# A change to a kernel

A Trainium2 kernel in Tile. Each change is traced through the code before it is run; then its result is given, and at the end why.

## The inputs

From the reference program:

~~~python
kernel_name = 'mk_recurrent_d1_jaxref_r8_0770d9'
_drawn_inputs = setup_inputs
def setup_inputs(seed: int=0):
    np.random.seed(seed)
    _w = jnp.asarray
    def _L0_attn_setup():
        import jax, jax.numpy as jnp
        import numpy as np
        K_FACTOR = 0.5
        key = jax.random.key(seed)
        k1, k2, k3, k4 = jax.random.split(key, 4)
        B, S, H, I = (1, 256, 512, 1376)
        x = jax.random.normal(k1, (B, S, H), dtype=jnp.float32)
        w_gate = jax.random.normal(k2, (I, H), dtype=jnp.float32) * 0.02
        w_up = jax.random.normal(k3, (I, H), dtype=jnp.float32) * 0.02
        w_down = jax.random.normal(k4, (H, I), dtype=jnp.float32) * 0.02
        return {'x': x, 'w_gate': w_gate, 'w_up': w_up, 'w_down': w_down}
    _L0_attn_in = _L0_attn_setup()
    def _L0_ffn_setup():
        import jax, jax.numpy as jnp
        import numpy as np
        DIM = 512
        INTER = 128
        E = 16
        GROUPS = 4
        LIM = 2
        K = 2
        SHARED_INTER = 2 * INTER
        SCALE = 1.0
        key = jax.random.key(seed)
        ks = jax.random.split(key, 16)
        def n(k, shape, s=0.02):
            return jax.random.normal(k, shape, jnp.float32) * s
        return {'x': jax.random.normal(ks[0], (1, 256, DIM), jnp.float32), 'router_w': n(ks[1], (DIM, E)), 'router_b': n(ks[2], (E,)), 'router_bias': n(ks[3], (E,), 1.0), 'ew1': n(ks[4], (E, DIM, INTER)), 'eb1': n(ks[5], (E, INTER)), 'ew2': n(ks[6], (E, DIM, INTER)), 'eb2': n(ks[7], (E, INTER)), 'ew3': n(ks[8], (E, INTER, DIM)), 'eb3': n(ks[9], (E, DIM)), 'sw1': n(ks[10], (DIM, SHARED_INTER)), 'sb1': n(ks[11], (SHARED_INTER,)), 'sw2': n(ks[12], (DIM, SHARED_INTER)), 'sb2': n(ks[13], (SHARED_INTER,)), 'sw3': n(ks[14], (SHARED_INTER, DIM)), 'sb3': n(ks[15], (DIM,))}
    _L0_ffn_in = _L0_ffn_setup()
    _d = {'L0_attn_x': _L0_attn_in['x'], 'L0_attn_w_gate': _L0_attn_in['w_gate'], 'L0_attn_w_up': _L0_attn_in['w_up'], 'L0_attn_w_down': _L0_attn_in['w_down'], 'L0_ffn_router_w': _L0_ffn_in['router_w'], 'L0_ffn_router_b': _L0_ffn_in['router_b'], 'L0_ffn_router_bias': _L0_ffn_in['router_bias'], 'L0_ffn_ew1': _L0_ffn_in['ew1'], 'L0_ffn_eb1': _L0_ffn_in['eb1'], 'L0_ffn_ew2': _L0_ffn_in['ew2'], 'L0_ffn_eb2': _L0_ffn_in['eb2'], 'L0_ffn_ew3': _L0_ffn_in['ew3'], 'L0_ffn_eb3': _L0_ffn_in['eb3'], 'L0_ffn_sw1': _L0_ffn_in['sw1'], 'L0_ffn_sb1': _L0_ffn_in['sb1'], 'L0_ffn_sw2': _L0_ffn_in['sw2'], 'L0_ffn_sb2': _L0_ffn_in['sb2'], 'L0_ffn_sw3': _L0_ffn_in['sw3'], 'L0_ffn_sb3': _L0_ffn_in['sb3']}
    _x0 = _d['L0_attn_x']
    _d['L0_attn_x'] = jax.random.normal(jax.random.fold_in(jax.random.key(seed), 1), (4, 256, 512), dtype=_x0.dtype)
    del _x0
    return _d
def setup_inputs(seed=0):
    import zlib
    import numpy as np
    out = dict(_drawn_inputs(seed))
    spreads = {}
    factors = {}
    for name, (base, spread) in spreads.items():
        noise = np.random.default_rng([zlib.crc32(name.encode()), seed]).standard_normal(out[name].shape)
        drawn = base * np.exp(spread * noise) if base else spread * noise
        out[name] = jnp.asarray(drawn.astype(out[name].dtype))
    for name, factor in factors.items():
        out[name] = (out[name] * factor).astype(out[name].dtype)
    return out
~~~

## The kernel

This version passes the check below.

~~~python
from contextlib import ExitStack
import concourse.bass as bass
import concourse.tile as tile
from concourse import mybir
from concourse.bass import ts
from concourse.masks import make_identity
from concourse._compat import with_exitstack
F32 = mybir.dt.float32
F16 = mybir.dt.float16
BF16 = mybir.dt.bfloat16
I32 = mybir.dt.int32
AF = mybir.ActivationFunctionType
ALU = mybir.AluOpType
AX = mybir.AxisListType
PSUM = bass.MemoryType.PSUM
DRAM = bass.MemoryType.DRAM
P = 128
H = 512
HC = H // P
I = 1376
IC = (I + P - 1) // P
K_DROP = I // 2
N_TOK = 1024
HALF = 512
TPH = HALF // P
E = 16
NG = 4
EPG = E // NG
NCH = E + 2
EPS = 1e-5
NEG = -3.0e38
COLS = [(0, 512), (512, 512), (1024, I - 1024)]
@with_exitstack
def swiglu_topk_gated_by_moe_kernel(
    ctx: ExitStack,
    tc: tile.TileContext,
    x: bass.AP,
    wg: bass.AP,
    wu: bass.AP,
    wd: bass.AP,
    wexp: bass.AP,
    bcols: bass.AP,
    b3: bass.AP,
    rw: bass.AP,
    rb: bass.AP,
    rbias: bass.AP,
    out: bass.AP,
):
    nc = tc.nc
    const = ctx.enter_context(tc.tile_pool(name="const", bufs=1))
    big = ctx.enter_context(tc.tile_pool(name="big", bufs=1))
    rows = ctx.enter_context(tc.tile_pool(name="rows", bufs=1))
    work = ctx.enter_context(tc.tile_pool(name="work", bufs=2))
    small = ctx.enter_context(tc.tile_pool(name="small", bufs=2))
    route = ctx.enter_context(tc.tile_pool(name="route", bufs=1))
    dram = ctx.enter_context(tc.tile_pool(name="dram", bufs=2, space=DRAM))
    ps = ctx.enter_context(tc.tile_pool(name="ps", bufs=4, space=PSUM))
    ps_y = ctx.enter_context(tc.tile_pool(name="ps_y", bufs=4, space=PSUM))
    def psum(name):
        return ps.tile([P, 512], F32, tag="mm", name=name)
    NT = N_TOK // P
    x_sb = big.tile([P, NT, H], F32, tag="x", name="x_sb")
    for t in range(NT):
        nc.sync.dma_start(x_sb[:, t, :], x[ts(t, P), :])
    wg_sb = big.tile([P, HC, I], F32, tag="wg", name="wg_sb")
    for c in range(HC):
        nc.sync.dma_start(wg_sb[:, c, :], wg[ts(c, P), :])
    rw_sb = const.tile([P, HC, E], F32, tag="rw", name="rw_sb")
    nc.gpsimd.dma_start(rw_sb, rw)
    rb_sb = const.tile([P, E], F32, tag="rb", name="rb_sb")
    nc.gpsimd.dma_start(rb_sb, rb.partition_broadcast(P))
    rbias_sb = const.tile([P, E], F32, tag="rbias", name="rbias_sb")
    nc.gpsimd.dma_start(rbias_sb, rbias.partition_broadcast(P))
    bcols_sb = const.tile([P, 2 * NCH], F32, tag="bcols", name="bcols_sb")
    nc.gpsimd.dma_start(bcols_sb, bcols)
    b3_sb = const.tile([E + 1, H], F32, tag="b3", name="b3_sb")
    nc.gpsimd.dma_start(b3_sb, b3)
    wu_sb = big.tile([P, HC, I], F32, tag="wu", name="wu_sb")
    wd_sb = big.tile([P, IC, H], F32, tag="wd", name="wd_sb")
    def load_down_weights():
        for c in range(HC):
            nc.gpsimd.dma_start(wu_sb[:, c, :], wu[ts(c, P), :])
        full = I // P
        nc.gpsimd.dma_start(
            wd_sb[:, :full, :], wd[: full * P, :].rearrange("(c p) h -> p c h", p=P)
        )
        nc.gpsimd.dma_start(wd_sb[: I - full * P, full, :], wd[full * P :, :])
    ident = const.tile([P, P], F32, tag="ident", name="ident")
    make_identity(nc, ident)
    eps_sb = const.tile([P, 1], F32, tag="eps", name="eps_sb")
    nc.vector.memset(eps_sb, EPS)
    order = const.tile([P, E], F32, tag="order", name="order")
    nc.gpsimd.iota(
        order, [[-1, E]], base=E, channel_multiplier=0, allow_small_or_imprecise_dtypes=True
    )
    ones = const.tile([P, I], BF16, tag="ones", name="ones")
    nc.gpsimd.memset(ones, 1.0)
    xnT = big.tile([P, HC, N_TOK], F32, tag="xnT", name="xnT")
    mv = const.tile([P, NT, 2], F32, tag="mv", name="mv")
    rstd = const.tile([P, NT], F32, tag="rstd", name="rstd")
    def layernorm(half):
        t0 = half * TPH
        for t in range(t0, t0 + TPH):
            st = small.tile([P, 6], F32, tag="st", name=f"st{t}")
            nc.vector.bn_stats(st, x_sb[:, t, :])
            nc.vector.bn_aggr(mv[:, t, :], st)
        r = rstd[:, t0 : t0 + TPH]
        var = mv[:, t0 : t0 + TPH, 1]
        ve = small.tile([P, TPH], F32, tag="ve", name=f"ve{half}")
        nc.vector.tensor_single_scalar(ve, var, EPS, ALU.add)
        sd = small.tile([P, TPH], F32, tag="sd", name=f"sd{half}")
        nc.scalar.activation(sd, var, AF.Sqrt, bias=eps_sb)
        r0 = small.tile([P, TPH], F32, tag="r0", name=f"r0_{half}")
        nc.vector.reciprocal(r0, sd)
        q = small.tile([P, TPH], F32, tag="q", name=f"q{half}")
        nc.vector.tensor_mul(q, r0, r0)
        nc.vector.tensor_mul(q, q, ve)
        nc.vector.tensor_scalar(q, q, -0.5, 1.5, ALU.mult, ALU.add)
        nc.vector.tensor_mul(r, r0, q)
        for t in range(t0, t0 + TPH):
            xn = work.tile([P, H], F32, tag="h", name=f"xn{t}", bufs=3)
            nc.vector.tensor_scalar(
                xn, x_sb[:, t, :], mv[:, t, 0:1], rstd[:, t : t + 1], ALU.subtract, ALU.mult
            )
            pt = psum(f"pt{t}")
            for c in range(HC):
                nc.tensor.transpose(pt[:, ts(c, P)], xn[:, ts(c, P)], ident)
            nc.scalar.copy(xnT[:, :, ts(t, P)], pt.rearrange("p (c n) -> p c n", c=HC))
    def bc(ap, n):
        return ap.unsqueeze(2).to_broadcast([P, TPH, n])
    def top2(v, n, tag):
        w = order[:, E - n :].unsqueeze(1).to_broadcast([P, TPH, n])
        marks = []
        for step in range(2):
            m = route.tile([P, TPH], F32, tag="tm", name=f"tm{tag}{step}")
            nc.vector.tensor_reduce(m, v, AX.X, ALU.max)
            pr = route.tile([P, TPH, n], F32, tag=f"pr{n}", name=f"pr{tag}{step}")
            nc.vector.tensor_tensor(pr, v, bc(m, n), ALU.is_equal)
            nc.vector.tensor_tensor(pr, pr, w, ALU.mult)
            f = route.tile([P, TPH], F32, tag="tf", name=f"tf{tag}{step}")
            nc.vector.tensor_reduce(f, pr, AX.X, ALU.max)
            oh = route.tile([P, TPH, n], F32, tag=f"oh{n}_{step}", name=f"oh{tag}{step}")
            nc.vector.tensor_tensor(oh, pr, bc(f, n), ALU.is_equal)
            marks.append(oh)
            if step == 0:
                v2 = route.tile([P, TPH, n], F32, tag=f"v2{n}", name=f"v2{tag}")
                nc.vector.scalar_tensor_tensor(v2, oh, NEG, v, ALU.mult, ALU.add)
                v = v2
        both = route.tile([P, TPH, n], F32, tag=f"both{n}", name=f"both{tag}")
        nc.vector.tensor_add(both, marks[0], marks[1])
        return both
    def router(half):
        t0 = half * TPH
        pl = psum(f"pl{half}")
        lv = pl[:, : TPH * E].rearrange("p (t e) -> p t e", t=TPH)
        for j in range(TPH):
            for c in range(HC):
                nc.tensor.matmul(
                    lv[:, j, :],
                    xnT[:, c, ts(t0 + j, P)],
                    rw_sb[:, c, :],
                    start=(c == 0),
                    stop=(c == HC - 1),
                )
        lg = route.tile([P, TPH, E], F32, tag="lg", name=f"lg{half}")
        nc.vector.tensor_tensor(
            lg, lv, rb_sb.unsqueeze(1).to_broadcast([P, TPH, E]), ALU.add
        )
        mx = route.tile([P, TPH], F32, tag="mx", name=f"mx{half}")
        nc.vector.tensor_reduce(mx, lg, AX.X, ALU.max)
        nc.vector.tensor_tensor(lg, lg, bc(mx, E), ALU.subtract)
        sc = route.tile([P, TPH, E], F32, tag="sc", name=f"sc{half}")
        nc.scalar.activation(sc, lg, AF.Exp)
        sm = route.tile([P, TPH], F32, tag="sm", name=f"sm{half}")
        nc.vector.tensor_reduce(sm, sc, AX.X, ALU.add)
        nc.vector.reciprocal(sm, sm)
        nc.vector.tensor_tensor(sc, sc, bc(sm, E), ALU.mult)
        nc.vector.tensor_tensor(
            sc, sc, rbias_sb.unsqueeze(1).to_broadcast([P, TPH, E]), ALU.add
        )
        gm = route.tile([P, TPH, NG], F32, tag="gm", name=f"gm{half}")
        nc.vector.tensor_reduce(
            gm, sc.rearrange("p t (g e) -> p t g e", g=NG), AX.X, ALU.max
        )
        keep = top2(gm, NG, f"g{half}")
        nc.vector.tensor_scalar(keep, keep, -1.0, -NEG, ALU.add, ALU.mult)
        mk = route.tile([P, TPH, E], F32, tag="mk", name=f"mk{half}")
        nc.vector.tensor_tensor(
            mk.rearrange("p t (g e) -> p (t g) e", g=NG),
            sc.rearrange("p t (g e) -> p (t g) e", g=NG),
            keep.rearrange("p t g -> p (t g)").unsqueeze(2).to_broadcast([P, TPH * NG, EPG]),
            ALU.add,
        )
        gate = top2(mk, E, f"e{half}")
        nc.vector.tensor_mul(gate, gate, sc)
        pg = psum(f"pg{half}")
        for j in range(TPH):
            nc.tensor.transpose(pg[:E, ts(j, P)], gate[:, j, :], ident)
        gT = small.tile([E + 1, HALF], F32, tag="gT", name=f"gT{half}")
        nc.vector.memset(gT, 1.0)
        nc.vector.tensor_copy(gT[:E, :], pg[:E, :])
        gd = dram.tile([E, HALF], F32, tag="gd", name=f"gd{half}")
        nc.sync.dma_start(gd, gT[:E, :])
        return gT, gd
    def gate_proj(t):
        s = rows.tile([P, I], F32, tag="s", name=f"s{t}", bufs=5)
        a = rows.tile([P, I], F32, tag="a", name=f"a{t}", bufs=4)
        for lo, n in COLS:
            pz = psum(f"pz{t}_{lo}")
            for c in range(HC):
                nc.tensor.matmul(
                    pz[:, :n],
                    xnT[:, c, ts(t, P)],
                    wg_sb[:, c, lo : lo + n],
                    start=(c == 0),
                    stop=(c == HC - 1),
                )
            nc.scalar.activation(s[:, lo : lo + n], pz[:, :n], AF.Silu)
        nc.vector.tensor_single_scalar(
            a.bitcast(I32), s.bitcast(I32), 0x7FFFFFFF, ALU.bitwise_and
        )
        return s, a
    class Search:
        def __init__(self, tiles, on_act, name):
            self.tiles, self.on_act, self.name = tiles, on_act, name
            self.cand = small.tile([P, len(tiles)], I32, tag=f"cand{on_act}", name=f"cand{name}")
            nc.vector.memset(self.cand.bitcast(F32), 2.0)
            self.bit = 30
        def count(self, i, cnt, c):
            junk = work.tile([P, I], BF16, tag="junk_d", name=f"jd{self.name}_{i}", bufs=1)
            nc.vector.tensor_scalar(
                junk, self.tiles[i], c, None, ALU.is_lt, ALU.add, accum_out=cnt
            )
        def step(self):
            b = self.bit
            if b < 0:
                return
            self.bit -= 1
            n = len(self.tiles)
            cnt = small.tile([P, n], F32, tag=f"cnt{self.on_act}", name=f"cnt{self.name}_{b}")
            cf = self.cand.bitcast(F32)
            for i in range(n):
                if self.on_act:
                    junk = work.tile([P, I], BF16, tag="junk_a", name=f"ja{self.name}_{b}_{i}", bufs=1)
                    nc.scalar.activation(
                        junk,
                        self.tiles[i],
                        AF.Sign,
                        bias=cf[:, i : i + 1],
                        scale=-1.0,
                        accum_out=cnt[:, i : i + 1],
                    )
                else:
                    self.count(i, cnt[:, i : i + 1], cf[:, i : i + 1])
            most = float(2 * (K_DROP - 1) - I if self.on_act else K_DROP - 1)
            flip = small.tile([P, n], I32, tag=f"flip{self.on_act}", name=f"flip{self.name}_{b}")
            nc.vector.tensor_scalar(flip, cnt, most, float(2**b), ALU.is_gt, ALU.mult)
            if b:
                nc.vector.scalar_tensor_tensor(
                    self.cand, flip, 1 << (b - 1), self.cand, ALU.bitwise_or, ALU.bitwise_xor
                )
            else:
                nc.vector.tensor_tensor(self.cand, self.cand, flip, ALU.bitwise_xor)
        def finish(self):
            while self.bit >= 0:
                self.step()
            n = len(self.tiles)
            if self.on_act:
                one = small.tile([P, n], I32, tag="one", name=f"one{self.name}")
                nc.vector.memset(one, 1)
                nxt = small.tile([P, n], I32, tag="nxt", name=f"nxt{self.name}")
                nc.vector.tensor_tensor(nxt, self.cand, one, ALU.add)
                cnt = small.tile([P, n], F32, tag="cntx", name=f"cntx{self.name}")
                for i in range(n):
                    self.count(i, cnt[:, i : i + 1], nxt.bitcast(F32)[:, i : i + 1])
                up = small.tile([P, n], I32, tag="up", name=f"up{self.name}")
                nc.vector.tensor_single_scalar(up, cnt, float(K_DROP - 1), ALU.is_le)
                nc.vector.tensor_tensor(self.cand, self.cand, up, ALU.add)
            return self.cand.bitcast(F32)
    def drop_smallest(t, s, a, thr):
        junk = work.tile([P, I], BF16, tag="junk_d", name=f"jl{t}", bufs=1)
        below = small.tile([P, 1], F32, tag="below", name=f"below{t}")
        nc.vector.tensor_scalar(junk, a, thr, None, ALU.is_lt, ALU.add, accum_out=below)
        nc.vector.tensor_single_scalar(below, below, float(-K_DROP), ALU.add)
        eq = work.tile([P, I], F16, tag="eq", name=f"eq{t}", bufs=1)
        nc.vector.tensor_scalar(eq, a, thr, None, ALU.is_equal)
        run = work.tile([P, I], F16, tag="run", name=f"run{t}", bufs=1)
        nc.vector.tensor_tensor_scan(run, ones, eq, below, ALU.mult, ALU.add)
        nc.vector.scalar_tensor_tensor(eq, run, 0.0, eq, ALU.is_gt, ALU.mult)
        nc.vector.scalar_tensor_tensor(run, a, thr, eq, ALU.is_gt, ALU.max)
        nc.gpsimd.tensor_tensor(s, s, run, ALU.mult)
    def load_expert(half, e):
        w = work.tile([P, 3 * H], F32, tag="wexp", name=f"wexp{half}_{e}")
        nc.sync.dma_start(w, wexp[e])
        return w
    def moe(half, gT, gd, each):
        cols = slice(half * HALF, (half + 1) * HALF)
        y = []
        for j in range(TPH):
            py = ps_y.tile([P, H], F32, tag="y", name=f"py{half}_{j}")
            nc.tensor.matmul(py, gT[:, ts(j, P)], b3_sb, start=True, stop=False)
            y.append(py)
        def up(e):
            w = load_expert(half, e)
            gb = None
            if e < E:
                gb = work.tile([P, HALF], F32, tag="gb", name=f"gb{half}_{e}", bufs=3)
                nc.sync.dma_start(gb, gd[e].partition_broadcast(P))
            pa, pb = psum(f"pa{half}_{e}"), psum(f"pb{half}_{e}")
            for k, pk in enumerate((pa, pb)):
                for c in range(HC):
                    nc.tensor.matmul(
                        pk,
                        w[:, k * H + c * P : k * H + (c + 1) * P],
                        xnT[:, c, cols],
                        start=(c == 0),
                        stop=(c == HC - 1),
                    )
            h = work.tile([P, HALF], F32, tag="h", name=f"h{half}_{e}", bufs=3)
            nc.scalar.activation(h, pa, AF.Silu, bias=bcols_sb[:, e : e + 1])
            nc.vector.scalar_tensor_tensor(
                h, pb, bcols_sb[:, NCH + e : NCH + e + 1], h, ALU.add, ALU.mult
            )
            if gb is not None:
                nc.gpsimd.tensor_tensor(h, h, gb, ALU.mult)
            return w, h
        def down(e, w, h):
            for j in range(TPH):
                nc.tensor.matmul(
                    y[j], h[:, ts(j, P)], w[:, 2 * H :], start=False, stop=(e == NCH - 1)
                )
        prev = None
        for e in range(NCH):
            cur = up(e)
            each(e)
            if prev is not None:
                down(e - 1, *prev)
            prev = cur
        down(NCH - 1, *prev)
        g = []
        for j in range(TPH):
            gj = work.tile([P, H], F32, tag="g", name=f"g{half}_{j}", bufs=TPH)
            nc.scalar.activation(gj, y[j], AF.Silu)
            g.append(gj)
        return g
    def up_down(t, s, g):
        for lo, n in COLS:
            pu = psum(f"pu{t}_{lo}")
            for c in range(HC):
                nc.tensor.matmul(
                    pu[:, :n],
                    xnT[:, c, ts(t, P)],
                    wu_sb[:, c, lo : lo + n],
                    start=(c == 0),
                    stop=(c == HC - 1),
                )
            nc.vector.tensor_mul(s[:, lo : lo + n], s[:, lo : lo + n], pu[:, :n])
        sT = work.tile([P, IC, P], F32, tag="sT", name=f"sT{t}", bufs=1)
        for c0 in range(0, IC, 4):
            n = min(4, IC - c0)
            pt = psum(f"ps{t}_{c0}")
            for c in range(c0, c0 + n):
                w = min(P, I - c * P)
                nc.tensor.transpose(pt[:w, ts(c - c0, P)], s[:, c * P : c * P + w], ident)
            full = min(n, I // P - c0)
            nc.scalar.copy(
                sT[:, c0 : c0 + full, :],
                pt[:, : full * P].rearrange("p (c n) -> p c n", c=full),
            )
            if full < n:
                w = I - (c0 + full) * P
                nc.scalar.copy(sT[:w, c0 + full, :], pt[:w, ts(full, P)])
        po = psum(f"po{t}")
        for c in range(IC):
            w = min(P, I - c * P)
            nc.tensor.matmul(
                po, sT[:w, c, :], wd_sb[:w, c, :], start=(c == 0), stop=(c == IC - 1)
            )
        nc.vector.tensor_mul(g, po, g)
        nc.gpsimd.tensor_tensor(g, g, x_sb[:, t, :], ALU.add)
        nc.sync.dma_start(out[ts(t, P), :], g)
    for half in range(2):
        layernorm(half)
    load_down_weights()
    routed = [router(half) for half in range(2)]
    S, A = {}, {}
    def half_moe(half):
        t0 = half * TPH
        searches = [
            Search([A[t0], A[t0 + 1]], False, f"d{half}"),
            Search([A[t0 + 2], A[t0 + 3]], True, f"a{half}"),
        ]
        def each(e):
            if e < E:
                for _ in range(2):
                    for q in searches:
                        q.step()
            elif e == E:
                for i, q in enumerate(searches):
                    thr = q.finish()
                    for k in range(2):
                        t = t0 + 2 * i + k
                        drop_smallest(t, S[t], A[t], thr[:, k : k + 1])
        return moe(half, *routed[half], each)
    for t in range(TPH):
        S[t], A[t] = gate_proj(t)
    g0 = half_moe(0)
    for j in range(TPH):
        up_down(j, S[j], g0[j])
        S[TPH + j], A[TPH + j] = gate_proj(TPH + j)
    g1 = half_moe(1)
    for j in range(TPH):
        up_down(TPH + j, S[TPH + j], g1[j])
def _layout(inputs):
    import numpy as np
    a = {k: np.asarray(v) for k, v in inputs.items()}
    def experts(routed, shared):
        sh = shared.reshape(H, 2, P).transpose(1, 0, 2)
        w = np.concatenate([routed, sh], 0)
        return w.reshape(NCH, HC, P, P).transpose(0, 2, 1, 3).reshape(NCH, P, H)
    w3 = np.concatenate([a["L0_ffn_ew3"], a["L0_ffn_sw3"].reshape(2, P, H)], 0)
    wexp = np.concatenate(
        [
            experts(a["L0_ffn_ew1"], a["L0_ffn_sw1"]),
            experts(a["L0_ffn_ew2"], a["L0_ffn_sw2"]),
            w3,
        ],
        2,
    )
    bcols = np.concatenate(
        [
            a["L0_ffn_eb1"],
            a["L0_ffn_sb1"].reshape(2, P),
            a["L0_ffn_eb2"],
            a["L0_ffn_sb2"].reshape(2, P),
        ],
        0,
    ).T
    arrays = {
        "x": a["L0_attn_x"].reshape(N_TOK, H),
        "wg": a["L0_attn_w_gate"].T,
        "wu": a["L0_attn_w_up"].T,
        "wd": a["L0_attn_w_down"].T,
        "wexp": wexp,
        "bcols": bcols,
        "b3": np.concatenate([a["L0_ffn_eb3"], a["L0_ffn_sb3"][None]], 0),
        "rw": a["L0_ffn_router_w"].reshape(HC, P, E).transpose(1, 0, 2),
        "rb": a["L0_ffn_router_b"],
        "rbias": a["L0_ffn_router_bias"],
    }
    return {k: np.ascontiguousarray(v) for k, v in arrays.items()}
def kernel(**inputs):
    import concourse.bacc as _bacc
    import concourse.tile as _tile
    from concourse import mybir as _mybir
    from concourse.bass_utils import run_bass_kernel_spmd as _run
    nc = _bacc.Bacc("TRN2", target_bir_lowering=False, num_devices=1)
    arrays, args = {}, []
    for name, a in _layout(inputs).items():
        arrays[f"in_{name}_dram"] = a
        args.append(
            nc.dram_tensor(f"in_{name}_dram", a.shape, _mybir.dt.from_np(a.dtype), kind="ExternalInput").ap()
        )
    args.append(nc.dram_tensor("out_0_dram", (N_TOK, H), F32, kind="ExternalOutput").ap())
    with _tile.TileContext(nc) as tc:
        swiglu_topk_gated_by_moe_kernel(tc, *args)
    r = _run(nc, [arrays], core_ids=[0])
    return r.results[0]["out_0_dram"].reshape(inputs["L0_attn_x"].shape)
~~~

## The check

Each version is built for the chip and then run in the instruction-level simulator with its race detector on. The run must end, and the outputs must be finite and agree with the reference within bounds. A version can fail by a data race, a semaphore race, a deadlock, NaN or inf, wrong values, a read of memory that it has not written, or a refusal by the build. The simulator fills memory that was never written with NaN and refuses most reads of bytes that still belong to an earlier tile. Tile gives a tile its slot at its first write; tiles of one tag take their slots in the order in which the code first writes them, while other ready work may be reordered; a deadlock over slots is found when the kernel is built.

## Change 1, to the kernel above

~~~diff
--- before.py
+++ after.py
@@ -30,8 +30,17 @@
 EPS = 1e-5
 NEG = -3.0e38
 COLS = [(0, 512), (512, 512), (1024, I - 1024)]
+AIM = K_DROP + 3.5
+C0 = 0.78
+DENS = 0.6135
+NEAR = 3.6**2
+ON_DVE = 2
+GAINS = (1.0, 1.0, 0.5, 0.5)
+ROW_BUFS = 5
+SLOTS = 2
+GW = I + E
 @with_exitstack
-def swiglu_topk_gated_by_moe_kernel(
+def general_path(
     ctx: ExitStack,
     tc: tile.TileContext,
     x: bass.AP,
@@ -411,6 +420,471 @@
     g1 = half_moe(1)
     for j in range(TPH):
         up_down(TPH + j, S[TPH + j], g1[j])
+@with_exitstack
+def quick_path(
+    ctx: ExitStack,
+    tc: tile.TileContext,
+    x: bass.AP,
+    wg: bass.AP,
+    wu: bass.AP,
+    wd: bass.AP,
+    wexp: bass.AP,
+    bcols: bass.AP,
+    b3: bass.AP,
+    rw: bass.AP,
+    rb: bass.AP,
+    rbias: bass.AP,
+    out: bass.AP,
+    flag: bass.AP,
+):
+    nc = tc.nc
+    NT = N_TOK // P
+    const = ctx.enter_context(tc.tile_pool(name="const", bufs=1))
+    big = ctx.enter_context(tc.tile_pool(name="big", bufs=1))
+    rows = ctx.enter_context(tc.tile_pool(name="rows", bufs=1))
+    work = ctx.enter_context(tc.tile_pool(name="work", bufs=2))
+    small = ctx.enter_context(tc.tile_pool(name="small", bufs=2))
+    route = ctx.enter_context(tc.tile_pool(name="route", bufs=1))
+    dram = ctx.enter_context(tc.tile_pool(name="dram", bufs=1, space=DRAM))
+    ps = ctx.enter_context(tc.tile_pool(name="ps", bufs=8, space=PSUM))
+    def psum(name):
+        return ps.tile([P, 512], F32, tag="mm", name=name)
+    def load_x(t, again=""):
+        xt = work.tile([P, H], F32, tag="x", name=f"x{again}{t}", bufs=4)
+        nc.sync.dma_start(xt, x[ts(t, P), :])
+        return xt
+    wg_sb = big.tile([P, IC * H], F32, tag="wgd", name="wg_sb")[:, : HC * GW].rearrange(
+        "p (c n) -> p c n", c=HC
+    )
+    wg_v = wg.rearrange("(c p) n -> p c n", p=P)
+    def load_wg(k):
+        lo, n = COLS[k]
+        nc.sync.dma_start(wg_sb[:, :, lo : lo + n], wg_v[:, :, lo : lo + n])
+    X = {0: load_x(0)}
+    load_wg(0)
+    for t in range(1, 4):
+        X[t] = load_x(t)
+    load_wg(1)
+    nc.sync.dma_start(wg_sb[:, :, I:], rw)
+    load_wg(2)
+    rb_sb = const.tile([P, E], F32, tag="rb", name="rb_sb")
+    nc.gpsimd.dma_start(rb_sb, rb.partition_broadcast(P))
+    rbias_sb = const.tile([P, E], F32, tag="rbias", name="rbias_sb")
+    nc.gpsimd.dma_start(rbias_sb, rbias.partition_broadcast(P))
+    bcols_sb = const.tile([P, 2 * NCH], F32, tag="bcols", name="bcols_sb")
+    nc.gpsimd.dma_start(bcols_sb, bcols)
+    b3_sb = const.tile([E + 1, H], F32, tag="b3", name="b3_sb")
+    nc.gpsimd.dma_start(b3_sb, b3)
+    ident = const.tile([P, P], F32, tag="ident", name="ident")
+    make_identity(nc, ident)
+    eps_sb = const.tile([P, 1], F32, tag="eps", name="eps_sb")
+    nc.vector.memset(eps_sb, EPS)
+    ones = const.tile([P, P], F32, tag="ones", name="ones")
+    nc.gpsimd.memset(ones, 1.0)
+    def iota(n, step, base, mult, name):
+        v = const.tile([P, n], F32, tag=name, name=name)
+        nc.gpsimd.iota(
+            v, [[step, n]], base=base, channel_multiplier=mult, allow_small_or_imprecise_dtypes=True
+        )
+        return v
+    order = iota(E, -1, E, 0, "order")
+    iota8 = iota(8, 1, K_DROP, 0, "iota8")
+    rowid = iota(3, 1, 3 * P * E, 3, "rowid")
+    expid = iota(1, 0, E, 0, "expid")
+    xnT = big.tile([P, HC, N_TOK], F32, tag="xnT", name="xnT")
+    mv = const.tile([P, NT, 2], F32, tag="mv", name="mv")
+    rstd = const.tile([P, NT], F32, tag="rstd", name="rstd")
+    def layernorm(t0, n):
+        for t in range(t0, t0 + n):
+            st = small.tile([P, 6], F32, tag="st", name=f"st{t}")
+            nc.vector.bn_stats(st, X[t])
+            nc.vector.bn_aggr(mv[:, t, :], st)
+        r = rstd[:, t0 : t0 + n]
+        var = mv[:, t0 : t0 + n, 1]
+        ve = small.tile([P, n], F32, tag="ve", name=f"ve{t0}")
+        nc.vector.tensor_single_scalar(ve, var, EPS, ALU.add)
+        sd = small.tile([P, n], F32, tag="sd", name=f"sd{t0}")
+        nc.scalar.activation(sd, var, AF.Sqrt, bias=eps_sb)
+        r0 = small.tile([P, n], F32, tag="r0", name=f"r0_{t0}")
+        nc.vector.reciprocal(r0, sd)
+        q = small.tile([P, n], F32, tag="q", name=f"q{t0}")
+        nc.vector.tensor_mul(q, r0, r0)
+        nc.vector.tensor_mul(q, q, ve)
+        nc.vector.tensor_scalar(q, q, -0.5, 1.5, ALU.mult, ALU.add)
+        nc.vector.tensor_mul(r, r0, q)
+        for t in range(t0, t0 + n):
+            xn = work.tile([P, H], F32, tag="xn", name=f"xn{t}")
+            nc.vector.tensor_scalar(
+                xn, X[t], mv[:, t, 0:1], rstd[:, t : t + 1], ALU.subtract, ALU.mult
+            )
+            pt = psum(f"pt{t}")
+            for c in range(HC):
+                nc.tensor.transpose(pt[:, ts(c, P)], xn[:, ts(c, P)], ident)
+            nc.scalar.copy(xnT[:, :, ts(t, P)], pt.rearrange("p (c n) -> p c n", c=HC))
+    lg = route.tile([P, NT, E], F32, tag="lg", name="lg")
+    asum = const.tile([P, NT], F32, tag="asum", name="asum")
+    S, A = {}, {}
+    def gate(t, k):
+        lo, n = COLS[k]
+        w = n + E if k == 2 else n
+        if k == 0:
+            S[t] = rows.tile([P, I], F32, tag=f"s{t}", name=f"s{t}")
+        pz = psum(f"pz{t}_{lo}")
+        for c in range(HC):
+            nc.tensor.matmul(
+                pz[:, :w],
+                xnT[:, c, ts(t, P)],
+                wg_sb[:, c, lo : lo + w],
+                start=(c == 0),
+                stop=(c == HC - 1),
+            )
+        nc.scalar.activation(S[t][:, lo : lo + n], pz[:, :n], AF.Silu)
+        if k == 2:
+            nc.vector.tensor_tensor(lg[:, t, :], pz[:, n : n + E], rb_sb, ALU.add)
+    def absolute(t):
+        A[t] = row(f"a{t}")[:, :I]
+        nc.scalar.activation(A[t], S[t], AF.Abs, accum_out=asum[:, t : t + 1])
+    def row(name):
+        return rows.tile([P, IC * P], F32, tag="row", name=name, bufs=ROW_BUFS)
+    bad = const.tile([P, NT + 1], F32, tag="bad", name="bad")
+    class Search:
+        def __init__(self, t0, n):
+            self.t0, self.n = t0, n
+            self.c = small.tile([P, n], F32, tag="c", name=f"c{t0}")
+            mean = asum[:, t0 : t0 + n]
+            nc.vector.tensor_single_scalar(self.c, mean, C0 / I, ALU.mult)
+            self.slope = small.tile([P, n], F32, tag="slope", name=f"slope{t0}")
+            nc.vector.tensor_single_scalar(self.slope, mean, -1.0 / (DENS * I * I), ALU.mult)
+        def step(self, k):
+            t0, n = self.t0, self.n
+            d = small.tile([P, n], F32, tag="d", name=f"d{t0}_{k}")
+            for i in range(n):
+                c, cnt = self.c[:, i : i + 1], d[:, i : i + 1]
+                if i < ON_DVE:
+                    junk = work.tile([P, I], BF16, tag="junk_d", name=f"jd{t0}_{k}_{i}", bufs=1)
+                    nc.vector.tensor_scalar(
+                        junk, A[t0 + i], c, None, ALU.is_lt, ALU.add, accum_out=cnt
+                    )
+                else:
+                    junk = work.tile([P, I], BF16, tag="junk_a", name=f"ja{t0}_{k}_{i}", bufs=1)
+                    nc.scalar.activation(
+                        junk, A[t0 + i], AF.Sign, bias=c, scale=-1.0, accum_out=cnt
+                    )
+            nc.vector.tensor_single_scalar(d[:, :ON_DVE], d[:, :ON_DVE], -AIM, ALU.add)
+            nc.vector.tensor_scalar(
+                d[:, ON_DVE:], d[:, ON_DVE:], 0.5, I / 2 - AIM, ALU.mult, ALU.add
+            )
+            m = small.tile([P, n], F32, tag="m", name=f"m{t0}_{k}")
+            nc.vector.tensor_mul(m, d, d)
+            nc.vector.scalar_tensor_tensor(m, m, NEAR, self.slope, ALU.is_gt, ALU.mult)
+            nc.vector.scalar_tensor_tensor(d, d, GAINS[k], m, ALU.mult, ALU.mult)
+            nc.vector.tensor_add(self.c, self.c, d)
+        def last(self, i0, i1):
+            t0, n = self.t0, self.n
+            if i0 == 0:
+                self.cnt = small.tile([P, n], F32, tag="cnt", name=f"cnt{t0}")
+                self.v = small.tile([P, n, 8], F32, tag="v", name=f"v{t0}")
+            for i in range(i0, i1):
+                w = rows.tile([P, I], F32, tag="w", name=f"w{t0 + i}")
+                nc.vector.tensor_scalar(
+                    w, A[t0 + i], self.c[:, i : i + 1], None, ALU.is_lt, ALU.add,
+                    accum_out=self.cnt[:, i : i + 1],
+                )
+                nc.vector.scalar_tensor_tensor(
+                    w, A[t0 + i], self.c[:, i : i + 1], A[t0 + i], ALU.is_lt, ALU.mult
+                )
+                nc.vector.max(self.v[:, i, :], w)
+        def thresholds(self):
+            t0, n = self.t0, self.n
+            def b8(ap):
+                return ap.unsqueeze(2).to_broadcast([P, n, 8])
+            hit = small.tile([P, n, 8], F32, tag="hit", name=f"hit{t0}")
+            nc.vector.tensor_tensor(
+                hit, iota8.unsqueeze(1).to_broadcast([P, n, 8]), b8(self.cnt), ALU.is_equal
+            )
+            nc.vector.tensor_mul(hit, hit, self.v)
+            self.thr = small.tile([P, n], F32, tag="thr", name=f"thr{t0}")
+            nc.vector.tensor_reduce(self.thr, hit, AX.X, ALU.add)
+            nc.vector.tensor_tensor(hit, self.v, b8(self.thr), ALU.is_gt)
+            over = small.tile([P, n], F32, tag="over", name=f"over{t0}")
+            nc.vector.tensor_reduce(over, hit, AX.X, ALU.add)
+            nc.vector.scalar_tensor_tensor(
+                over, over, float(K_DROP), self.cnt, ALU.add, ALU.is_equal
+            )
+            nc.vector.scalar_tensor_tensor(over, self.thr, 0.0, over, ALU.is_gt, ALU.mult)
+            nc.vector.tensor_scalar(bad[:, t0 : t0 + n], over, -1.0, 1.0, ALU.mult, ALU.add)
+        def mask(self, i):
+            t = self.t0 + i
+            nc.vector.scalar_tensor_tensor(
+                S[t], A[t], self.thr[:, i : i + 1], S[t], ALU.is_gt, ALU.mult
+            )
+    def expert_tiles(name):
+        w12 = work.tile([P, 2 * H], F32, tag="w12", name=f"w12{name}")
+        w3 = work.tile([P, H], F32, tag="w3", name=f"w3{name}", bufs=4)
+        return w12, w3
+    def bc(ap, n):
+        return ap.unsqueeze(2).to_broadcast([P, NT, n])
+    def top2(v, n, tag):
+        w = order[:, E - n :].unsqueeze(1).to_broadcast([P, NT, n])
+        marks = []
+        for step in range(2):
+            m = route.tile([P, NT], F32, tag="tm", name=f"tm{tag}{step}")
+            nc.vector.tensor_reduce(m, v, AX.X, ALU.max)
+            pr = route.tile([P, NT, n], F32, tag=f"pr{n}", name=f"pr{tag}{step}")
+            nc.vector.tensor_tensor(pr, v, bc(m, n), ALU.is_equal)
+            nc.vector.tensor_tensor(pr, pr, w, ALU.mult)
+            f = route.tile([P, NT], F32, tag="tf", name=f"tf{tag}{step}")
+            nc.vector.tensor_reduce(f, pr, AX.X, ALU.max)
+            oh = route.tile([P, NT, n], F32, tag=f"oh{n}_{step}", name=f"oh{tag}{step}")
+            nc.vector.tensor_tensor(oh, pr, bc(f, n), ALU.is_equal)
+            marks.append(oh)
+            if step == 0:
+                v2 = route.tile([P, NT, n], F32, tag=f"v2{n}", name=f"v2{tag}")
+                nc.vector.scalar_tensor_tensor(v2, oh, NEG, v, ALU.mult, ALU.add)
+                v = v2
+        both = route.tile([P, NT, n], F32, tag=f"both{n}", name=f"both{tag}")
+        nc.vector.tensor_add(both, marks[0], marks[1])
+        return both
+    def scores():
+        mx = route.tile([P, NT], F32, tag="mx", name="mx")
+        nc.vector.tensor_reduce(mx, lg, AX.X, ALU.max)
+        nc.vector.tensor_tensor(lg, lg, bc(mx, E), ALU.subtract)
+        sc = route.tile([P, NT, E], F32, tag="sc", name="sc")
+        nc.scalar.activation(sc, lg, AF.Exp)
+        sm = route.tile([P, NT], F32, tag="sm", name="sm")
+        nc.vector.tensor_reduce(sm, sc, AX.X, ALU.add)
+        nc.vector.reciprocal(sm, sm)
+        nc.vector.tensor_tensor(sc, sc, bc(sm, E), ALU.mult)
+        nc.vector.tensor_tensor(
+            sc, sc, rbias_sb.unsqueeze(1).to_broadcast([P, NT, E]), ALU.add
+        )
+        return sc
+    def router():
+        sc = scores()
+        gm = route.tile([P, NT, NG], F32, tag="gm", name="gm")
+        nc.vector.tensor_reduce(
+            gm, sc.rearrange("p t (g e) -> p t g e", g=NG), AX.X, ALU.max
+        )
+        keep = top2(gm, NG, "g")
+        nc.vector.tensor_scalar(keep, keep, -1.0, -NEG, ALU.add, ALU.mult)
+        mk = route.tile([P, NT, E], F32, tag="mk", name="mk")
+        nc.vector.tensor_tensor(
+            mk.rearrange("p t (g e) -> p (t g) e", g=NG),
+            sc.rearrange("p t (g e) -> p (t g) e", g=NG),
+            keep.rearrange("p t g -> p (t g)").unsqueeze(2).to_broadcast([P, NT * NG, EPG]),
+            ALU.add,
+        )
+        both = top2(mk, E, "e")
+        pc = psum("pc")
+        nc.tensor.matmul(
+            pc[:, : NT * E], ones, both.rearrange("p t e -> p (t e)"), start=True, stop=True
+        )
+        use = route.tile([P, E], F32, tag="use", name="use")
+        nc.vector.tensor_reduce(
+            use, pc[:, : NT * E].rearrange("p (t e) -> p e t", t=NT), AX.X, ALU.add
+        )
+        nc.vector.scalar_tensor_tensor(use, use, 0.0, order, ALU.is_gt, ALU.mult)
+        first = route.tile([P, 8], F32, tag="first", name="first")
+        nc.vector.max(first, use)
+        nc.vector.tensor_single_scalar(
+            bad[:, NT : NT + 1], first[:, SLOTS : SLOTS + 1], 0.0, ALU.is_gt
+        )
+        back = route.tile([P, SLOTS], F32, tag="back", name="back")
+        nc.vector.tensor_single_scalar(back, first[:, :SLOTS], -3.0 * P, ALU.mult)
+        wrow = route.tile([P, SLOTS, 3], I32, tag="wrow", name="wrow")
+        for j in range(SLOTS):
+            nc.vector.tensor_scalar(wrow[:, j, :], rowid, back[:, j : j + 1], None, ALU.add)
+        grow = route.tile([P, SLOTS], I32, tag="grow", name="grow")
+        nc.vector.tensor_scalar(
+            grow, first[:, :SLOTS], -1.0, expid[:, 0:1], ALU.mult, ALU.add
+        )
+        gates = both
+        nc.vector.tensor_mul(gates, both, sc)
+        gT = route.tile([E + 1, N_TOK], F32, tag="gT", name="gT")
+        nc.vector.memset(gT, 1.0)
+        for half in range(2):
+            pg = psum(f"pg{half}")
+            for j in range(4):
+                nc.tensor.transpose(pg[:E, ts(j, P)], gates[:, 4 * half + j, :], ident)
+            nc.vector.tensor_copy(gT[:E, ts(half, 512)], pg[:E, :])
+        gd = dram.tile([E, N_TOK], F32, tag="gd", name="gd")
+        nc.sync.dma_start(gd, gT[:E, :])
+        slots = []
+        for j in range(SLOTS):
+            w = expert_tiles(f"slot{j}")
+            for k, part in enumerate((w[0][:, :H], w[0][:, H:], w[1])):
+                nc.gpsimd.indirect_dma_start(
+                    out=part,
+                    out_offset=None,
+                    in_=wexp.rearrange("e p (k h) -> (e p k) h", k=3),
+                    in_offset=bass.IndirectOffsetOnAxis(ap=wrow[:, j, k : k + 1], axis=0),
+                )
+            gb = rows.tile([P, N_TOK], F32, tag=f"gb{j}", name=f"gb{j}")
+            nc.gpsimd.indirect_dma_start(
+                out=gb,
+                out_offset=None,
+                in_=gd,
+                in_offset=bass.IndirectOffsetOnAxis(ap=grow[:, j : j + 1], axis=0),
+            )
+            mark = route.tile([P, E], F32, tag="mark", name=f"mark{j}")
+            nc.vector.tensor_scalar(mark, use, first[:, j : j + 1], None, ALU.is_equal)
+            b = route.tile([P, 2], F32, tag=f"bs{j}", name=f"bs{j}")
+            for k in range(2):
+                tmp = route.tile([P, E], F32, tag="btmp", name=f"btmp{j}{k}")
+                nc.vector.scalar_tensor_tensor(
+                    tmp, bcols_sb[:, k * NCH : k * NCH + E], 1.0, mark, ALU.mult, ALU.mult,
+                    accum_out=b[:, k : k + 1],
+                )
+            slots.append((w, b[:, 0:1], b[:, 1:2], gb))
+        return gT, slots
+    def up(t):
+        for lo, n in COLS:
+            pu = psum(f"pu{t}_{lo}")
+            for c in range(HC):
+                nc.tensor.matmul(
+                    pu[:, :n],
+                    xnT[:, c, ts(t, P)],
+                    wu_sb[:, c, lo : lo + n],
+                    start=(c == 0),
+                    stop=(c == HC - 1),
+                )
+            nc.vector.tensor_mul(S[t][:, lo : lo + n], S[t][:, lo : lo + n], pu[:, :n])
+    def expert(name, w, b1, b2, gb):
+        h = rows.tile([P, N_TOK], F32, tag=f"h{name}", name=f"h{name}")
+        for half in range(2):
+            cols = ts(half, 512)
+            pa, pb = psum(f"pa{name}_{half}"), psum(f"pb{name}_{half}")
+            for k, pk in enumerate((pa, pb)):
+                for c in range(HC):
+                    nc.tensor.matmul(
+                        pk,
+                        w[0][:, k * H + c * P : k * H + (c + 1) * P],
+                        xnT[:, c, cols],
+                        start=(c == 0),
+                        stop=(c == HC - 1),
+                    )
+            nc.scalar.activation(h[:, cols], pa, AF.Silu, bias=b1)
+            nc.vector.scalar_tensor_tensor(h[:, cols], pb, b2, h[:, cols], ALU.add, ALU.mult)
+            if gb is not None:
+                nc.gpsimd.tensor_tensor(h[:, cols], h[:, cols], gb[:, cols], ALU.mult)
+        return w[1], h
+    def finish(t, gT, ex):
+        xt = load_x(t, "r")
+        py = psum(f"py{t}")
+        nc.tensor.matmul(py, gT[:, ts(t, P)], b3_sb, start=True, stop=False)
+        for i, (w, h) in enumerate(ex):
+            nc.tensor.matmul(
+                py, h[:, ts(t, P)], w, start=False, stop=(i == len(ex) - 1)
+            )
+        g = work.tile([P, H], F32, tag="xn", name=f"g{t}")
+        nc.scalar.activation(g, py, AF.Silu)
+        s = S[t]
+        sT = row(f"sT{t}").rearrange("p (c n) -> p c n", c=IC)
+        for c0 in range(0, IC, 4):
+            n = min(4, IC - c0)
+            pt = psum(f"ps{t}_{c0}")
+            for c in range(c0, c0 + n):
+                w = min(P, I - c * P)
+                nc.tensor.transpose(pt[:w, ts(c - c0, P)], s[:, c * P : c * P + w], ident)
+            full = min(n, I // P - c0)
+            nc.scalar.copy(
+                sT[:, c0 : c0 + full, :],
+                pt[:, : full * P].rearrange("p (c n) -> p c n", c=full),
+            )
+            if full < n:
+                w = I - (c0 + full) * P
+                nc.scalar.copy(sT[:w, c0 + full, :], pt[:w, ts(full, P)])
+        po = psum(f"po{t}")
+        for c in range(IC):
+            w = min(P, I - c * P)
+            nc.tensor.matmul(
+                po, sT[:w, c, :], wd_sb[:w, c, :], start=(c == 0), stop=(c == IC - 1)
+            )
+        nc.vector.tensor_mul(g, po, g)
+        nc.gpsimd.tensor_tensor(g, g, xt, ALU.add)
+        nc.sync.dma_start(out[ts(t, P), :], g)
+    layernorm(0, 2)
+    layernorm(2, 2)
+    for t in range(4, NT):
+        X[t] = load_x(t)
+    shared = []
+    for e in range(E, NCH):
+        w = expert_tiles(f"shared{e}")
+        nc.sync.dma_start(w[0], wexp[e, :, : 2 * H])
+        nc.sync.dma_start(w[1], wexp[e, :, 2 * H :])
+        shared.append((w, bcols_sb[:, e : e + 1], bcols_sb[:, NCH + e : NCH + e + 1], None))
+    wu_sb = big.tile([P, HC, I], F32, tag="wu", name="wu_sb")
+    wu_v = wu.rearrange("(c p) n -> p c n", p=P)
+    for lo, n in COLS:
+        nc.sync.dma_start(wu_sb[:, :, lo : lo + n], wu_v[:, :, lo : lo + n])
+    for k in range(3):
+        for t in range(4):
+            gate(t, k)
+    layernorm(4, 4)
+    for t in range(4):
+        absolute(t)
+    qa = Search(0, 4)
+    for t in range(4, NT):
+        for k in range(3):
+            gate(t, k)
+        qa.step(t - 4)
+    wd_sb = big.tile([P, IC * H], F32, tag="wgd", name="wd_sb").rearrange(
+        "p (c n) -> p c n", c=IC
+    )
+    full = I // P
+    nc.sync.dma_start(
+        wd_sb[:, :full, :], wd[: full * P, :].rearrange("(c p) h -> p c h", p=P)
+    )
+    nc.sync.dma_start(wd_sb[: I - full * P, full, :], wd[full * P :, :])
+    ex = [expert("s0", *shared[0])]
+    qa.last(0, 4)
+    ex.append(expert("s1", *shared[1]))
+    qa.thresholds()
+    gT, routed = router()
+    for t in range(4):
+        qa.mask(t)
+        absolute(4 + t)
+        up(t)
+    qb = Search(4, 4)
+    for t in range(4, NT):
+        qb.step(t - 4)
+        up(t)
+    ex.append(expert("r0", *routed[0]))
+    qb.last(0, 4)
+    ex.append(expert("r1", *routed[1]))
+    qb.thresholds()
+    for t in range(NT):
+        if t < 4:
+            qb.mask(t)
+        finish(t, gT, ex)
+    worst = small.tile([P, 1], F32, tag="worst", name="worst")
+    nc.vector.tensor_reduce(worst, bad, AX.X, ALU.add)
+    pf = psum("pf")
+    nc.tensor.matmul(pf[:1, :1], worst, ones[:, 0:1], start=True, stop=True)
+    nc.vector.tensor_single_scalar(flag[:1, :], pf[:1, :1], 0.0, ALU.is_gt)
+def swiglu_topk_gated_by_moe_kernel(
+    tc: tile.TileContext,
+    x: bass.AP,
+    wg: bass.AP,
+    wu: bass.AP,
+    wd: bass.AP,
+    wexp: bass.AP,
+    bcols: bass.AP,
+    b3: bass.AP,
+    rw: bass.AP,
+    rb: bass.AP,
+    rbias: bass.AP,
+    out: bass.AP,
+):
+    nc = tc.nc
+    args = (x, wg, wu, wd, wexp, bcols, b3, rw, rb, rbias, out)
+    with ExitStack() as keep:
+        pool = keep.enter_context(tc.tile_pool(name="flag", bufs=1))
+        flag = pool.tile([P, 1], I32, tag="flag", name="flag")
+        quick_path(tc, *args, flag)
+        v = nc.values_load(flag[0:1, 0:1], min_val=0, max_val=1)
+        with tc.If(v > 0):
+            general_path(tc, *args)
 def _layout(inputs):
     import numpy as np
     a = {k: np.asarray(v) for k, v in inputs.items()}
~~~

### Trace

1. The diff, in order.
- Hunk 1: new constants (`AIM` 691.5, `SLOTS` 2, `ROW_BUFS` 5, `GW` 1392); the old kernel becomes `general_path`.
- Hunk 2a: `quick_path` and its pools: one SBUF tag `wgd` for wg+router columns and later wd, `row` with 5 slots, PSUM tag `mm` with 8 banks.
- Hunk 2b: layernorm over tile groups, `gate` with the router logits folded in, `absolute`, and a fixed-slope `Search` finished by a top-8.
- Hunk 2c: a router over 8 tiles, indirect DMAs for two experts, `bad`.
- Hunk 2d: `expert`, `up`, `finish`, the schedule, `flag`.
- Hunk 2e: a wrapper with `values_load` and `tc.If(v > 0)`.

2. Does `quick_path` fit SBUF? Bytes per partition, each tile padded to 32.
- const: 64+64+160+2048+512+32+512+64+32+32+32+64+32+32+64 = 3744.
- big: 22528+16384+22016 = 60928.
- rows: 8×5504 + 5×5632 + 5504 + 2×4096 + 4×4096 = 102272.
- work: 8192+4096+8192+8192+2752+2752 = 34176.
- small: (13×32 + 2×128)×2 = 1344.
- route: 9472, of which `gT` is 4096.
- flag: 32.

The total is 211968. The Trainium skill's SBUF page gives about 208 KiB usable, about 212,800 bytes, so about 850 bytes remain.

3. Does `general_path` still fit beside `flag`? big 99328, rows 49536, work 49408, const 6048, small 5120, route 2560, flag 32: 212032, also within about 208 KiB. `with_exitstack` closes the quick pools before it opens its own. PSUM is 8 banks in the first path and 4+4 in the second.

4. Tag `wgd`, one slot. wg uses 4×1392 = 5568 of 5632 floats. `gate(t, 2)` reads columns 1024 to 1392, width 368: 352 from `load_wg(2)` and 16 from `wg_sb[:, :, I:]` loaded with `rw`. All are written. `wd_sb` is first written after the code of `gate(7, 2)`, the last wg reader, so the slot frees without needing anything behind the wd load.

5. Tag `row`, 5 slots. `a0..a3` take four and `a4` the fifth. `a5` needs `a0` free: its last reader is `qa.mask(0)`, emitted before `absolute(5)`. `a6` and `a7` follow masks 1 and 2; `sT0` takes the slot of `a3` after mask 3. `sT1` needs `a4`, last read by `qb.mask(0)` at t=0, before `finish(1)`. `sT4` needs `a7`, read by the mask at t=3. No cycle appears.

6. Other rotations. `x`: X4 waits for X0's normalisation, which is already emitted; the reload `xr4` waits for the add of `xr0`. `w12`, two slots: slot0 and slot1 need the shared experts' up matmuls, and both `expert("s0")` and `expert("s1")` precede `router()`. `w3` has four slots for four live tiles. `xn` alternates, `g` being released by the output DMA. PSUM `py` is released by the Silu, early in `finish`.

7. Is the mask order sound? `up(4..7)` multiplies S before `qb.mask`, but `A` was taken earlier by `absolute(4 + t)`, and mask and product commute. `finish(4)` comes after `qb.mask(3)` on S[7] and `qb.mask(0)` on S[4]. Every row is masked before its transpose.

8. Search arithmetic. DVE columns count below c. ACT columns give 2·cnt − 1376, and ×0.5 + 688 − 691.5 yields cnt − 691.5. A count of 688..695 leaves |d| ≤ 3.5 < 3.6, so c stays. In `last`, `w` keeps values below c and `max` returns the largest eight in descending order. With cnt = 688 + j, v[j] is the 688th smallest, and `iota8` = 688 + j selects it. Middle case: cnt 691 gives j = 3 with three values above, so 3 + 688 == cnt and `bad` is 0. A tie with v[2] makes `over` 2 and sets `bad`. A missed count gives thr 0 and sets `bad`. Failed convergence therefore raises the flag; it cannot silently drop a wrong set.

9. Router. `order` is 16 − e, and `use` holds it for any expert chosen by any token. Top-8 gives `first`; a nonzero third entry sets `bad[:, 8]`. `wrow` = 6144 + 3p + k − 384·first = 384e + 3p + k, exactly the row of `(e p k) h`. For e=15, p=127, k=2 that is 6143 of 6912 rows, inside. `grow` = 16 − first = e, inside 16. The spread of `router_bias` (1.0) dominates softmax scores near 1/16, so two experts are likely. Gates for tokens that do not use an expert are zero.

10. Who writes `gd` before the indirect reads? `nc.sync.dma_start(gd, gT[:E, :])` writes a DRAM pool tile, whose access history orders the read after it. `gT` row 16 keeps the memset 1.0 for the shared bias row of `b3`. `both` is overwritten by gates after the `pc` matmul reads it; that is a tracked write after read.

11. Operand legality. Each DVE instruction has at most one PSUM input (`lg`, `S*pu`, `po*g`), as the skill's PSUM page requires; GpSimd takes only SBUF (`h`, `gb`, `xt`). Integer indices are converted from exact fp32 values below 2^24. `accum_out` on `scalar_tensor_tensor` into fp32 `b` is a new form; the one nonzero entry in `mark` makes its sum the chosen bias. Whether that form is accepted is not settled by the printed lines, and nothing contradicts it.

12. Unwritten bytes? The last IC chunk has 96 rows: `sT[:96, 10]`, `wd_sb[:96, 10]` and `pt[:96]` are written and read with the same bound. At c0=8, n=3 and full=2, so the full copy covers chunks 8 and 9 only. All columns of `bad` are set: 0..3 by qa, 4..7 by qb, 8 by the router.

13. PSUM accumulation. Every `psum()` tile owns a bank, and in `quick_path` each one filled by plain matmuls holds one group; `py` begins with the bias matmul at `start=True` and ends with `ex[3]` at stop. Four transposes in `pg` do not accumulate. The ACT and DVE readers of `pz` share a bank, and Tile serialises them.

14. Wrapper. `flag[:1, :]` is written from `pf` before `values_load` reads `flag[0:1, 0:1]`, and is 0 or 1. If taken, `general_path` rewrites all of `out` from inputs; if not, the quick result stands. Both writers of `out` go through tracked DRAM accesses.

15. Weighing. No certain fault was found. The riskiest new access is the indirect gather into reused `w12` slots and from `gd`; the bounded `wrow`/`grow` arithmetic and the tracked `gd` write close it. The remaining doubt is the margin of about 850 bytes and the new instruction forms, including `tc.If`. The forecast is a pass.

Verdict before the run: it passes the check (chance of passing: 80 in 100).

### Result

The version passed the check.

## Why change 1 passed

A near version deadlocked:

~~~text
DeadlockException: Deadlock detected!
Tile x7_198 (needed by I-199, InstDMACopy from kernel.py::454) is waiting for a slot of tag 'x' of pool 'work' (bufs=3); all of that tag's slots are held by x4_192, x5_194, x6_196.
Tile wd_sb_503 (needed by I-504, InstDMACopy from kernel.py::835) is waiting for a slot of tag 'wgd' of pool 'big' (bufs=1); all of that tag's slots are held by wg_sb_82.
If the tiles on a line above must be live at the same time, raise bufs= for their tag or give some of them another tag.
  line 939, in kernel: with _tile.TileContext(nc) as tc:
~~~

From that version to this one:

~~~diff
--- before.py
+++ after.py
@@ -451,5 +451,5 @@
         return ps.tile([P, 512], F32, tag="mm", name=name)
     def load_x(t, again=""):
-        xt = work.tile([P, H], F32, tag="x", name=f"x{again}{t}", bufs=3)
+        xt = work.tile([P, H], F32, tag="x", name=f"x{again}{t}", bufs=4)
         nc.sync.dma_start(xt, x[ts(t, P), :])
         return xt
~~~

The place that the near version breaks is `layernorm(4, 4)`. Its first loop runs `bn_stats` on X[4] to X[7]. Only then come `ve`, `sd`, `reciprocal` and the `tensor_mul` that fills all four columns of `rstd`. The second loop, which reads each `X[t]` for the last time, needs those columns. No x tile of the group can be freed before the fourth is loaded, so four slots must coexist.

`bufs=4` on tag `x` gives exactly that. The earlier groups, `layernorm(0, 2)` and `layernorm(2, 2)`, need only two at once, so X[0] to X[3] free their slots without help.

The near version has `bufs=3`. Its message names the cycle: `x7_198` waits while `x4_192`, `x5_194` and `x6_196` hold every slot. Their release needs statistics of the tile that cannot load. The second line follows from it: with token tiles 4 to 7 never normalised, their `gate` calls cannot run, so `wg_sb_82` is never released to `wd_sb_503`.

The rule comes from the code and the message: a tag needs as many slots as one group keeps live. That deadlock is a build result, so no program reaches a chip. The simulator pass settles nothing about the chip.

The trace in hindsight. The closest to the deciding point is step 6, which treats tag `x` as a rotation, "X4 waits for X0's normalisation", and is right about that. It never counts that `layernorm(4, 4)` holds X[4] to X[7] together, so four slots are the minimum; this is the risk the near version exposes, and the trace left it open.

Recounted, steps 2 and 3 hold: 211968 and 212032 bytes, against about 208 KiB. The pass settles the doubts of steps 11 and 15 as far as the check goes: the space margin, `accum_out` on `scalar_tensor_tensor`, and `tc.If` were accepted. Whether the run took the `general_path` branch is not shown.

To carry over. When a change makes a group of tiles wait for one joint statistic before any is consumed, count the tiles of that group against the `bufs` of their tag; checking only that each slot's previous user is released is not enough.
